# A change to a kernel

A Trainium2 kernel in Tile for eight cores. Each change is traced through the code before it is run; then its result is given, and at the end why.

## The inputs

From the reference program:

~~~python
kernel_name = 'mk_decoder_preln_d1_seqx_r4_36b8fe'
~~~

The reference program's inputs, by name, type and shape, before any split over the cores:

~~~text
x: bfloat16 [32, 256, 256]
ctx_768: bfloat16 [32, 77, 192]
L0_attn_Wq: bfloat16 [64, 256]
L0_attn_Wk: bfloat16 [64, 256]
L0_attn_Wphi: bfloat16 [64]
L0_attn_Wy_w: bfloat16 [256, 256]
L0_attn_Wy_b: bfloat16 [256]
L0_attn_We_w: bfloat16 [256, 64]
L0_attn_We_b: bfloat16 [256]
L0_xattn_Wq: bfloat16 [256, 256]
L0_xattn_bq: bfloat16 [256]
L0_xattn_Wk: bfloat16 [192, 256]
L0_xattn_bk: bfloat16 [256]
L0_xattn_Wv: bfloat16 [192, 256]
L0_xattn_bv: bfloat16 [256]
L0_xattn_Wo: bfloat16 [256, 256]
L0_xattn_bo: bfloat16 [256]
L0_ffn_Wr: bfloat16 [256, 8]
L0_ffn_br: bfloat16 [8]
L0_ffn_W1: bfloat16 [8, 256, 512]
L0_ffn_b1: bfloat16 [8, 512]
L0_ffn_W2: bfloat16 [8, 512, 256]
L0_ffn_b2: bfloat16 [8, 256]
~~~

## The kernel

This version passes the check below.

~~~python
import numpy as np
import ml_dtypes
import concourse.tile as tile
from concourse import mybir
BF = mybir.dt.bfloat16
F32 = mybir.dt.float32
ALU = mybir.AluOpType
AF = mybir.ActivationFunctionType
AX = mybir.AxisListType
CORES = ("core_a", "core_b", "hbm")
NB = 4
C = 256
A = 64
NK = 77
CH = 16
WP = 64
NCL = 4
NPOOL = 8
def input_shard_spec():
    return {"x": (CORES, None, None), "ctx_768": (CORES, None, None)}
def _np_consts():
    ident = np.eye(128, dtype=np.float32)
    gm = np.zeros((128, 128), np.float32)
    for g in range(2):
        gm[g * 64:(g + 1) * 64, g::2] = 1.0
    hm = np.zeros((128, 8), np.float32)
    for h in range(8):
        hm[h * 16:(h + 1) * 16, h] = 1.0
    negE = np.zeros((128, 16, NK), np.float32)
    for h in range(16):
        negE[h, h, :] = -1.0
    selE = np.zeros((128, 8, 128), np.float32)
    for e in range(8):
        selE[e, e, :] = 1.0
    iota8 = np.tile(np.arange(8, dtype=np.float32), (128, 1))
    return ident, gm, hm, negE, selE, iota8
def kernel(tc, ins, outs):
    nc = tc.nc
    out = outs[0]
    V, S, G, T, SY = nc.vector, nc.scalar, nc.gpsimd, nc.tensor, nc.sync
    ident_n, gm_n, hm_n, negE_n, selE_n, iota_n = _np_consts()
    b16 = ml_dtypes.bfloat16
    def inl(name, arr, dt=b16):
        return nc.inline_tensor(np.ascontiguousarray(arr.astype(dt)), name=name)
    from contextlib import ExitStack
    with ExitStack() as st:
        E = st.enter_context
        cp = E(tc.sbuf_pool(name="const", bufs=1))
        wk = E(tc.sbuf_pool(name="work", bufs=2))
        zp = E(tc.sbuf_pool(name="zp", bufs=3))
        ep = E(tc.sbuf_pool(name="ep", bufs=3))
        etp = E(tc.sbuf_pool(name="etp", bufs=6))
        w3 = E(tc.sbuf_pool(name="w3", bufs=3))
        hp = E(tc.sbuf_pool(name="hp", bufs=1))
        p_tr = E(tc.psum_pool(name="p_tr", bufs=2))
        p_s = E(tc.psum_pool(name="p_s", bufs=1))
        p_a = E(tc.psum_pool(name="p_a", bufs=1))
        p_b = E(tc.psum_pool(name="p_b", bufs=1))
        p_y = E(tc.psum_pool(name="p_y", bufs=1))
        p_big = E(tc.psum_pool(name="p_big", bufs=2))
        def small(shape, dt, name, pool=None):
            return (pool or p_a).tile(shape, dt, name=name, tag="m")
        def cload(name, arr, shape, dt=BF, ndt=b16, eng=None):
            t = cp.tile(list(shape), dt, name=name)
            d = inl(name + "_d", arr, ndt)
            (eng or SY).dma_start(out=t[:], in_=d[:])
            return t
        ident = cload("ident", ident_n, (128, 128))
        identf = cload("identf", ident_n, (128, 128), F32, np.float32)
        xb = []
        for b in range(NB):
            t = cp.tile([128, 2, C], BF, name=f"xb{b}")
            SY.dma_start(out=t[:], in_=ins["x"][b].rearrange("(t p) c -> p t c", p=128))
            xb.append(t)
        wqk = cp.tile([128, C], BF, name="wqk")
        SY.dma_start(out=wqk[0:64, :], in_=ins["L0_attn_Wq"][:, :])
        SY.dma_start(out=wqk[64:128, :], in_=ins["L0_attn_Wk"][:, :])
        wy = cp.tile([128, 2, C], BF, name="wy")
        SY.dma_start(out=wy[:], in_=ins["L0_attn_Wy_w"][:, :].rearrange("(t p) c -> p t c", p=128))
        we = cp.tile([128, 2, 2, A], BF, name="we")
        for g in range(2):
            SY.dma_start(out=we[:, :, g, :], in_=ins["L0_attn_We_w"][:, :].rearrange("(t p) a -> p t a", p=128))
        wsel = cp.tile([128, WP], BF, name="wsel")
        V.memset(wsel[:], 0.0)
        SY.dma_start(out=wsel[0:64, 0:1], in_=ins["L0_attn_Wphi"][:].rearrange("(a o) -> a o", o=1))
        SY.dma_start(out=wsel[64:128, 1:2], in_=ins["L0_attn_Wphi"][:].rearrange("(a o) -> a o", o=1))
        yb = cp.tile([2, C], BF, name="yb")
        SY.dma_start(out=yb[0:1, :], in_=ins["L0_attn_Wy_b"][:].rearrange("(o c) -> o c", o=1))
        SY.dma_start(out=yb[1:2, :], in_=ins["L0_attn_We_b"][:].rearrange("(o c) -> o c", o=1))
        gm = cload("gm", gm_n, (128, 128))
        hm = cload("hm", hm_n, (128, 8))
        negE = cload("negE", negE_n, (128, 16, NK))
        selE = cload("selE", selE_n, (128, 8, 128))
        iota8 = cload("iota8", iota_n, (128, 8), F32, np.float32)
        xwq = cp.tile([128, 2, C], BF, name="xwq")
        SY.dma_start(out=xwq[:], in_=ins["L0_xattn_Wq"][:, :].rearrange("(t p) c -> p t c", p=128))
        xwk = cp.tile([96, 2, C], BF, name="xwk")
        SY.dma_start(out=xwk[:], in_=ins["L0_xattn_Wk"][:, :].rearrange("(t p) c -> p t c", p=96))
        xwv = cp.tile([96, 2, C], BF, name="xwv")
        SY.dma_start(out=xwv[:], in_=ins["L0_xattn_Wv"][:, :].rearrange("(t p) c -> p t c", p=96))
        xwo = cp.tile([128, 2, C], BF, name="xwo")
        SY.dma_start(out=xwo[:], in_=ins["L0_xattn_Wo"][:, :].rearrange("(t p) c -> p t c", p=128))
        cols = cp.tile([128, 3, 2], BF, name="cols")
        for k, nm in enumerate(("L0_xattn_bq", "L0_xattn_bk", "L0_xattn_bv")):
            for t_ in range(2):
                SY.dma_start(out=cols[:, k, t_:t_ + 1], in_=ins[nm][t_ * 128:(t_ + 1) * 128].rearrange("(p o) -> p o", o=1))
        bo = cp.tile([1, C], BF, name="bo")
        SY.dma_start(out=bo[:], in_=ins["L0_xattn_bo"][:].rearrange("(o c) -> o c", o=1))
        ctx = cp.tile([NK, NB, 192], BF, name="ctx")
        SY.dma_start(out=ctx[:], in_=ins["ctx_768"][:, :, :].rearrange("b k d -> k b d"))
        wr = cp.tile([128, 2, 8], BF, name="wr")
        SY.dma_start(out=wr[:], in_=ins["L0_ffn_Wr"][:, :].rearrange("(t p) e -> p t e", p=128))
        brr = cp.tile([128, 8], BF, name="brr")
        SY.dma_start(out=brr[:], in_=ins["L0_ffn_br"][:].rearrange("(o c) -> o c", o=1).to_broadcast([128, 8]))
        b2 = cp.tile([128, C], BF, name="b2")
        V.memset(b2[:], 0.0)
        SY.dma_start(out=b2[0:8, :], in_=ins["L0_ffn_b2"][:, :])
        w1 = cp.tile([128, 8, 2, 512], BF, name="w1")
        w2 = cp.tile([128, 8, 4, C], BF, name="w2")
        ones_row = cp.tile([2, 128], BF, name="ones_row")
        V.memset(ones_row[:], 1.0)
        cneg = cp.tile([128, 128], BF, name="cneg")
        V.memset(cneg[:], -0.5e-4)
        epsq = cp.tile([128, 1], F32, name="epsq")
        V.memset(epsq[:], 1e-8)
        epsln = cp.tile([128, 2], F32, name="epsln")
        V.memset(epsln[:], 1e-5)
        mhalf = cp.tile([128, 2], F32, name="mhalf")
        V.memset(mhalf[:], -0.5)
        mone = cp.tile([128, 1], F32, name="mone")
        V.memset(mone[:], -1.0)
        wqT = cp.tile([128, 2, 2, A], BF, name="wqT")
        wkT = cp.tile([128, 2, 2, A], BF, name="wkT")
        for cc in range(2):
            ps = small([128, 128], BF, "ps_w")
            T.transpose(ps[:], wqk[:, cc * 128:(cc + 1) * 128], ident[:])
            for g in range(2):
                V.tensor_copy(wqT[:, cc, g, :], ps[:, 0:64])
                V.tensor_copy(wkT[:, cc, g, :], ps[:, 64:128])
        wyT = cp.tile([128, 2, C], BF, name="wyT")
        for dt_ in range(2):
            for cc in range(2):
                ps = small([128, 128], BF, "ps_w")
                T.transpose(ps[:], wy[:, dt_, cc * 128:(cc + 1) * 128], ident[:])
                V.tensor_copy(wyT[:, cc, dt_ * 128:(dt_ + 1) * 128], ps[:])
        weT = cp.tile([128, C], BF, name="weT")
        for ct in range(2):
            ps = small([128, 128], BF, "ps_w")
            T.transpose(ps[:], we[:, ct].rearrange("p g a -> p (g a)"), ident[:])
            V.tensor_copy(weT[:, ct * 128:(ct + 1) * 128], ps[:])
        ball = cp.tile([128, C], F32, name="ball")
        ps = small([128, C], F32, "ps_w")
        T.matmul(ps[:], lhsT=cneg[:], rhs=weT[:], start=True, stop=False)
        T.matmul(ps[:], lhsT=ones_row[0:2, 0:128], rhs=yb[:], start=False, stop=True)
        V.tensor_copy(ball[:], ps[:])
        colsf = cp.tile([128, 3, 2], F32, name="colsf")
        V.tensor_copy(colsf[:], cols[:])
        bqs = cp.tile([128, 2], F32, name="bqs")
        V.tensor_scalar(out=bqs[:], in0=cols[:, 0, :], scalar1=0.25, scalar2=None, op0=ALU.mult)
        bo2 = cp.tile([128, C], BF, name="bo2")
        V.memset(bo2[:], 0.0)
        one0 = cp.tile([128, 128], BF, name="one0")
        V.memset(one0[:], 0.0)
        V.memset(one0[0:1, :], 1.0)
        mqs, ohs = [], []
        for k in range(2):
            mqs.append(cp.tile([128, 128], BF, name=f"mq{k}"))
            V.memset(mqs[k][:], 0.0)
            ohs.append(cp.tile([128, 128], BF, name=f"oh{k}"))
            V.memset(ohs[k][:], 0.0)
        ps = small([1, C], F32, "ps_w")
        for cc in range(2):
            T.matmul(ps[:], lhsT=cols[:, 2, cc:cc + 1], rhs=xwo[:, cc, :], start=(cc == 0), stop=False)
        T.matmul(ps[:], lhsT=ones_row[0:1, 0:1], rhs=bo[:], start=False, stop=True)
        V.tensor_copy(bo2[0:1, :], ps[:])
        def layernorm(src, dst, nm):
            st_ = wk.tile([128, 6], F32, name=f"st{nm}", tag="ln_st")
            mv = wk.tile([128, 2], F32, name=f"mv{nm}", tag="ln_mv")
            rs = wk.tile([128, 1], F32, name=f"rs{nm}", tag="ln_rs")
            mr = wk.tile([128, 1], F32, name=f"mr{nm}", tag="ln_mr")
            V.bn_stats(out=st_[:], in_=src)
            V.bn_aggr(out=mv[:], in_=st_[:])
            G.tensor_tensor(out=rs[:], in0=mv[:, 1:2], in1=epsln[:, 0:1], op=ALU.add)
            G.tensor_tensor(out=rs[:], in0=rs[:], in1=mhalf[:, 0:1], op=ALU.pow)
            G.tensor_tensor(out=mr[:], in0=mv[:, 0:1], in1=rs[:], op=ALU.mult)
            G.tensor_tensor(out=mr[:], in0=mr[:], in1=mone[:], op=ALU.mult)
            G.tensor_scalar(out=dst, in0=src, scalar1=rs[:, 0:1], scalar2=mr[:, 0:1], op0=ALU.mult, op1=ALU.add)
        def transp(src, pool=None):
            ps = small([128, 2, 128], BF, "ps_t", pool)
            for cc in range(2):
                T.transpose(ps[:, cc, :], src[:, cc * 128:(cc + 1) * 128], ident[:])
            return ps
        kbd = {}
        vaug = {}
        qkv = {}
        x1s = {}
        sTs = {}
        eTs = {}
        every = [nc.dram_tensor(f"every{n}", [8, 128, C], BF) for n in range(2 * NB)]
        def stage_w(e):
            SY.dma_start(out=w1[:, e], in_=ins["L0_ffn_W1"][e].rearrange("(t p) f -> p t f", p=128))
            SY.dma_start(out=w2[:, e], in_=ins["L0_ffn_W2"][e].rearrange("(t p) c -> p t c", p=128))
            r = wk.tile([128, 512], BF, name="w1row", tag="w1row")
            SY.dma_start(out=r[:], in_=ins["L0_ffn_W1"][e, 255:256, :].to_broadcast([128, 512]))
            yield
            yield
            V.tensor_tensor(out=w1[:, e], in0=w1[:, e], in1=r[:, None, :].to_broadcast([128, 2, 512]), op=ALU.subtract)
            SY.dma_start(out=w1[127:128, e, 1, :], in_=ins["L0_ffn_b1"][e:e + 1, :])
            yield
        def stage_kv(b):
            ps = small([96, 2, NK + 1], BF, "ps_c", p_y)
            for t_ in range(2):
                T.transpose(ps[:, t_, 0:NK], ctx[:, b, t_ * 96:(t_ + 1) * 96], ident[0:NK, 0:NK])
            yield
            cT = wk.tile([96, 2, NK], BF, name="cT")
            V.tensor_copy(cT[:], ps[:, :, 0:NK])
            kT = wk.tile([128, 2, NK], BF, name="kT")
            ps_ = small([128, 2 * NK + C], F32, "ps_k", p_y)
            ps = ps_[:, 0:2 * NK].rearrange("p (h k) -> p h k", k=NK)
            for hh in range(2):
                for t_ in range(2):
                    T.matmul(ps[:, hh, :], lhsT=xwk[:, t_, hh * 128:(hh + 1) * 128], rhs=cT[:, t_, :], start=(t_ == 0), stop=(t_ == 1))
            psv = ps_[0:NK, 2 * NK:2 * NK + C]
            for t_ in range(2):
                T.matmul(psv, lhsT=cT[:, t_, :], rhs=xwv[:, t_, :], start=(t_ == 0), stop=(t_ == 1))
            yield
            for hh in range(2):
                V.tensor_scalar(out=kT[:, hh, :], in0=ps[:, hh, :], scalar1=colsf[:, 1, hh:hh + 1], scalar2=None, op0=ALU.add)
            va = wk.tile([NK, 16, 17], BF, name="va")
            V.memset(va[:, :, 16:17], 1.0)
            V.tensor_copy(va[:, :, 0:16], psv.rearrange("k (h d) -> k h d", d=16))
            vaug[b] = va
            yield
            kb = wk.tile([128, 2, 8, NK], BF, name="kbd")
            for hh in range(2):
                G.tensor_tensor(out=kb[:, hh], in0=kT[:, hh, None, :].to_broadcast([128, 8, NK]),
                                in1=hm[:, :, None].to_broadcast([128, 8, NK]), op=ALU.mult)
                yield
            kbd[b] = kb
        def stage_a(b):
            xT = wk.tile([128, 2, 2, 128], BF, name="xT1")
            xns = []
            for t_ in range(2):
                xn = wk.tile([128, C], BF, name="xn1")
                layernorm(xb[b][:, t_, :], xn[:], "1")
                xns.append(xn)
            yield
            yield
            for t_ in range(2):
                ps = transp(xns[t_], p_y)
                yield
                V.tensor_copy(xT[:, :, t_, :], ps[:])
            xf = xT[:].rearrange("p c t n -> p c (t n)")
            psqk = small([128, 2, C], F32, "ps_q", p_y)
            psq, psk = psqk[:, 0, :], psqk[:, 1, :]
            for cc in range(2):
                T.matmul(psq, lhsT=wqT[:, cc].rearrange("p g a -> p (g a)"), rhs=xf[:, cc, :], start=(cc == 0), stop=(cc == 1))
            for cc in range(2):
                T.matmul(psk, lhsT=wkT[:, cc].rearrange("p g a -> p (g a)"), rhs=xf[:, cc, :], start=(cc == 0), stop=(cc == 1))
            yield
            qf = wk.tile([128, 128], F32, name="qf")
            kk = wk.tile([128, C], BF, name="kk")
            V.tensor_copy(kk[:], psk)
            for g in range(2):
                V.tensor_copy(qf[g * 64:(g + 1) * 64, :], psq[g * 64:(g + 1) * 64, :].rearrange("p (i g) -> p i g", g=2)[:, :, g])
            vy = wk.tile([128, 2, C], BF, name="vy")
            qkv[b] = (qf, kk, vy)
            ps = small([128, 2, C], F32, "ps_vy", p_y)
            for jt in range(2):
                for cc in range(2):
                    T.matmul(ps[:, jt, :], lhsT=xf[:, cc, jt * 128:(jt + 1) * 128], rhs=wyT[:, cc, :], start=(cc == 0), stop=(cc == 1))
            yield
            V.tensor_tensor(out=vy[:], in0=ps[:], in1=ball[:, None, :].to_broadcast([128, 2, C]), op=ALU.add)
        NU = 2 * NB
        NCK = 64 // CH
        zs, es = {}, {}
        def make_z(c):
            n, ck = divmod(c, NCK)
            b, u = divmod(n, 2)
            qf, kk, _ = qkv[b]
            p0 = u * 64 + ck * CH
            z = zp.tile([128, CH, C], BF, name="z")
            zs[c] = z
            nd = (CH - NPOOL) // 4
            for st_ in range(4):
                if st_ * 4 < NPOOL:
                    h = st_ * 4
                    G.tensor_tensor(out=z[:, h:h + 4, :], in0=kk[:, None, :].to_broadcast([128, 4, C]),
                                    in1=qf[:, p0 + h:p0 + h + 4, None].to_broadcast([128, 4, C]), op=ALU.add)
                for h in range(NPOOL + st_ * nd, NPOOL + (st_ + 1) * nd):
                    V.tensor_scalar(out=z[:, h, :], in0=kk[:], scalar1=qf[:, p0 + h:p0 + h + 1], scalar2=0.0, op0=ALU.add, op1=ALU.max)
                if st_ == 3:
                    V.tensor_scalar(out=z[:, 0:NPOOL, :], in0=z[:, 0:NPOOL, :], scalar1=0.0, scalar2=None, op0=ALU.max)
                yield
        def sqrt(c):
            z = zs.pop(c)
            e = ep.tile([128, CH, 2, 128], BF, name="e")
            es[c] = e
            S.activation(e[:].rearrange("p a b c -> p (a b c)"), z[:].rearrange("p a b -> p (a b)"), AF.Sqrt, bias=epsq[:, 0:1])
        def el_pe(n, k):
            if k == 0:
                sTs[n] = p_s.tile([128, 2, 128 + WP], F32, name="sT")
                eTs[n] = []
            ck, g4 = divmod(k, CH // 4)
            if g4 == 0:
                eTs[n].append(etp.tile([128, CH, 2, 128], BF, name="eT"))
            e, eT, sT = es[n * NCK + ck], eTs[n][ck], sTs[n]
            tr = p_tr.tile([128, 4, 2, 128], BF, name="tr")
            for kk_ in range(4):
                h = g4 * 4 + kk_
                pl = ck * CH + h
                for jh in range(2):
                    T.transpose(tr[:, kk_, jh, :], e[:, h, jh, :], ident[:])
                    T.matmul(sT[:, jh, 2 * pl:2 * pl + WP], lhsT=e[:, h, jh, :], rhs=wsel[:], start=True, stop=True)
            def evac():
                V.tensor_copy(eT[:, g4 * 4:g4 * 4 + 4].rearrange("p a b c -> p (a b c)"), tr[:].rearrange("p a b c -> p (a b c)"))
            return evac
        def el(n):
            ev = None
            for k in range(16):
                e2 = el_pe(n, k)
                if ev:
                    ev()
                ev = e2
                if k < 15:
                    yield
            ev()
            yield
        def stage_sm(n):
            b, u = divmod(n, 2)
            sS = wk.tile([128, 2, 128], F32, name="sS")
            V.tensor_copy(sS[:], sTs[n][:, :, 0:128])
            sI = small([128, 2, 128], F32, "sI")
            for jh in range(2):
                T.transpose(sI[:, jh, :], sS[:, jh, :], identf[:])
            yield
            nm = wk.tile([128, 1], F32, name="nm")
            V.tensor_reduce(out=nm[:], in_=sI[:].rearrange("p a b -> p (a b)"), axis=AX.X, op=ALU.max, negate=True)
            ex = wk.tile([128, 2, 128], BF, name="ex")
            den = wk.tile([128, 1], F32, name="den")
            S.activation(ex[:].rearrange("p a b -> p (a b)"), sI[:].rearrange("p a b -> p (a b)"), AF.Exp, bias=nm[:, 0:1], accum_out=den[:])
            yield "exp"
            rden = wk.tile([128, 1], F32, name="rden")
            V.tensor_scalar(out=rden[:], in0=den[:], scalar1=1e-9, scalar2=None, op0=ALU.add)
            V.reciprocal(out=rden[:], in_=rden[:])
            xTp = small([128, 2, 128], BF, "xTp")
            for jh in range(2):
                T.transpose(xTp[:, jh, :], ex[:, jh, :], ident[:])
            yield
            exT = wk.tile([128, 2, 128 + WP], BF, name="exT")
            V.memset(exT[:, :, 128:128 + WP], 0.0)
            V.tensor_copy(exT[:, :, 0:128], xTp[:])
            pe = small([128, 128 + WP], F32, "pe")
            for pl in range(64):
                for jh in range(2):
                    T.matmul(pe[:, 2 * pl:2 * pl + WP], lhsT=eTs[n][pl // CH][:, pl % CH, jh, :], rhs=exT[:, jh, 2 * pl:2 * pl + WP], start=(jh == 0), stop=(jh == 1))
                if pl % 16 == 15:
                    yield
            vy = qkv[b][2]
            E2 = wk.tile([128, 128], BF, name="E2")
            V.tensor_tensor(out=E2[:], in0=pe[:, 0:128], in1=gm[:], op=ALU.mult)
            ps = small([128, C], F32, "ps_o")
            for jh in range(2):
                T.matmul(ps[:], lhsT=exT[:, jh, 0:128], rhs=vy[:, jh, :], start=(jh == 0), stop=False)
            T.matmul(ps[:], lhsT=E2[:], rhs=weT[:], start=False, stop=True)
            yield
            x1 = w3.tile([128, C], F32, name="x1")
            V.scalar_tensor_tensor(out=x1[:], in0=ps[:], scalar=rden[:, 0:1], in1=xb[b][:, u, :], op0=ALU.mult, op1=ALU.add)
            x1s[n] = x1
            xn = wk.tile([128, C], BF, name="xn2")
            layernorm(x1[:], xn[:], "2")
            yield
            yield
            pt = transp(xn)
            yield
            xT = wk.tile([128, 2, 128], BF, name="xT2")
            V.tensor_copy(xT[:], pt[:])
            ps = small([128, 2, 128], F32, "ps_xq")
            for hh in range(2):
                for cc in range(2):
                    T.matmul(ps[:, hh, :], lhsT=xwq[:, cc, hh * 128:(hh + 1) * 128], rhs=xT[:, cc, :], start=(cc == 0), stop=(cc == 1))
            yield
            qT = wk.tile([128, 2, 128], BF, name="qT")
            for hh in range(2):
                V.tensor_scalar(out=qT[:, hh, :], in0=ps[:, hh, :], scalar1=0.25, scalar2=bqs[:, hh:hh + 1], op0=ALU.mult, op1=ALU.add)
            mq = mqs[n % 2]
            for hh in range(2):
                pss = []
                for h4 in range(2):
                    ps = p_big.tile([128, 4, NK], F32, name="ps_sm", tag="big")
                    T.matmul(ps[:], lhsT=qT[:, hh, :], rhs=kbd[b][:, hh, h4 * 4:h4 * 4 + 4, :], start=True, stop=True)
                    pss.append(ps)
                yield
                for h4 in range(2):
                    V.tensor_reduce(out=mq[:, hh * 8 + h4 * 4:hh * 8 + h4 * 4 + 4], in_=pss[h4][:], axis=AX.X, op=ALU.max)
            ps = small([128, 128], BF, "ps_mt")
            T.transpose(ps[:], mq[:], ident[:])
            yield
            mT = wk.tile([128, 128], BF, name="mT")
            V.tensor_copy(mT[:], ps[:])
            yield "exp"
            PT = hp.tile([NK, 16, 128], BF, name="PT")
            for h4 in range(4):
                ps = p_big.tile([NK, 4, 128], F32, name="ps_sT", tag="big")
                for k in range(4):
                    h = h4 * 4 + k
                    T.matmul(ps[:, k, :], lhsT=kbd[b][:, h // 8, h % 8, :], rhs=qT[:, h // 8, :], start=True, stop=False)
                    T.matmul(ps[:, k, :], lhsT=negE[:, h, :], rhs=mT[:], start=False, stop=True)
                S.activation(PT[:, h4 * 4:h4 * 4 + 4, :], ps[:], AF.Exp)
                yield
            yield "done"
            ps = p_big.tile([128, 16, 17], F32, name="ps_av", tag="big")
            for h in range(16):
                T.matmul(ps[:, h, :], lhsT=PT[:, h, :], rhs=vaug[b][:, h, :], start=True, stop=True)
            yield
            rd = wk.tile([128, 16], F32, name="rd")
            V.reciprocal(out=rd[:], in_=ps[:, :, 16])
            at = wk.tile([128, C], BF, name="at")
            V.tensor_tensor(out=at[:].rearrange("p (h d) -> p h d", d=16), in0=ps[:, :, 0:16],
                            in1=rd[:, :, None].to_broadcast([128, 16, 16]), op=ALU.mult)
            pt = transp(at, p_b)
            yield
            aT = wk.tile([128, 2, 128], BF, name="aT")
            V.tensor_copy(aT[:], pt[:])
            ps = small([128, C], F32, "ps_wo", p_b)
            for cc in range(2):
                T.matmul(ps[:], lhsT=aT[:, cc, :], rhs=xwo[:, cc, :], start=(cc == 0), stop=False)
            T.matmul(ps[:], lhsT=one0[:], rhs=bo2[:], start=False, stop=True)
            yield
            x2 = w3.tile([128, C], F32, name="x2")
            V.tensor_tensor(out=x2[:], in0=ps[:], in1=x1[:], op=ALU.add)
            xn = wk.tile([128, C], BF, name="xn3")
            layernorm(x2[:], xn[:], "3")
            yield
            yield
            pt = transp(xn, p_b)
            yield
            xT = wk.tile([128, 2, 128], BF, name="xT3")
            V.tensor_copy(xT[:], pt[:])
            V.memset(xn[:, 255:256], 1.0)
            ps = small([128, 8], F32, "ps_r", p_b)
            for cc in range(2):
                T.matmul(ps[:], lhsT=xT[:, cc, :], rhs=wr[:, cc, :], start=(cc == 0), stop=(cc == 1))
            yield
            lg = wk.tile([128, 8], F32, name="lg")
            V.tensor_tensor(out=lg[:], in0=ps[:], in1=brr[:], op=ALU.add)
            m8 = wk.tile([128, 8], F32, name="m8")
            i8 = wk.tile([128, 8], mybir.dt.uint32, name="i8")
            V.max_with_indices(out_max=m8[:], out_indices=i8[:], in_=lg[:])
            nm = wk.tile([128, 1], F32, name="rnm")
            V.tensor_scalar(out=nm[:], in0=m8[:, 0:1], scalar1=-1.0, scalar2=None, op0=ALU.mult)
            ifl = wk.tile([128, 1], F32, name="ifl")
            V.tensor_copy(ifl[:], i8[:, 0:1])
            oh = ohs[n % 2]
            V.tensor_scalar(out=oh[:, 0:8], in0=iota8[:], scalar1=ifl[:, 0:1], scalar2=None, op0=ALU.is_equal)
            pt = small([128, 2, 128], BF, "ps_t3", p_b)
            T.transpose(pt[:, 0, :], oh[:], ident[:])
            T.transpose(pt[:, 1, :], xn[:, 128:256], ident[:])
            yield
            oneT = wk.tile([128, 128], BF, name="oneT")
            V.tensor_copy(oneT[:], pt[:, 0, :])
            V.tensor_copy(xT[:, 1, :], pt[:, 1, :])
            mb = hp.tile([128, 8, 128], BF, name="mb")
            xm = hp.tile([128, 8, 2, 128], BF, name="xm")
            pms = []
            for e4 in range(2):
                pm = p_big.tile([128, 4, 128], F32, name="ps_mb", tag="big")
                for k in range(4):
                    T.matmul(pm[:, k, :], lhsT=selE[:, e4 * 4 + k, :], rhs=oneT[:], start=True, stop=True)
                pms.append(pm)
            yield
            for e4 in range(2):
                V.tensor_copy(mb[:, e4 * 4:e4 * 4 + 4, :], pms[e4][:])
                yield
            for e in range(8):
                V.tensor_tensor(out=xm[:, e], in0=xT[:], in1=mb[:, e, None, :].to_broadcast([128, 2, 128]), op=ALU.mult)
                if e % 4 == 3:
                    yield
            yield "gelu"
            hT = hp.tile([128, 8, 4, 128], BF, name="hT")
            for e in range(8):
                ph = p_big.tile([128, 4, 128], F32, name="ph", tag="big")
                for ft in range(4):
                    for cc in range(2):
                        T.matmul(ph[:, ft, :], lhsT=w1[:, e, cc, ft * 128:(ft + 1) * 128], rhs=xm[:, e, cc, :], start=(cc == 0), stop=(cc == 1))
                S.activation(hT[:, e], ph[:], AF.Gelu)
                yield
            yield "done"
            pr = wk.tile([128, 8], F32, name="pr")
            sm = wk.tile([128, 1], F32, name="sm")
            S.activation(pr[:], lg[:], AF.Exp, bias=nm[:, 0:1], accum_out=sm[:])
            yield "done"
            wgt = wk.tile([128, 1], F32, name="wgt")
            V.reciprocal(out=wgt[:], in_=sm[:])
            y = small([128, C], F32, "y", p_y)
            T.matmul(y[:], lhsT=oneT[:], rhs=b2[:], start=True, stop=False)
            for e in range(8):
                for ft in range(4):
                    T.matmul(y[:], lhsT=hT[:, e, ft, :], rhs=w2[:, e, ft, :], start=False, stop=(e == 7 and ft == 3))
                if e % 2:
                    yield
            ob = wk.tile([128, C], BF, name="ob")
            V.scalar_tensor_tensor(out=ob[:], in0=y[:], scalar=wgt[:, 0:1], in1=x2[:], op0=ALU.mult, op1=ALU.add)
            ev = every[n]
            with tc.collective(replica_groups=[list(range(8))], shared_outs=[ev[:]], sems=1) as cc:
                (recv,) = cc.sems
                inc = cc.remote_dma_broadcast_einops(ev[:], ob[:], remote_sem=recv, repeat="R p f -> S R p f")
                cc.wait_inc(recv, inc, acquire=[ev[:]])
            ov = out[:, :, :].rearrange("(r b) (t p) c -> b t r p c", b=NB, p=128)
            SY.dma_start(out=ov[b, u], in_=ev[:])
            yield
        def go(g):
            for r in g:
                yield
                if r is not None:
                    return
        def chain(*gs):
            for g in gs:
                yield from g
        def take(it, k=1):
            for _ in range(k):
                next(it, None)
        def drain(it):
            for _ in it:
                pass
        E_ = mybir.EngineType
        with tc.manual_schedule(engines={E_.Activation, E_.DVE, E_.PE, E_.Pool}):
            drain(stage_a(0))
            for c in range(2):
                drain(make_z(c))
                sqrt(c)
            for c in (2, 3):
                drain(make_z(c))
            units, els = {}, {0: el(0)}
            for n in range(NU + 3):
                bg = []
                if n - 1 in units:
                    bg.append((go(units[n - 1]), 14))
                if n - 2 in units:
                    bg.append((go(units[n - 2]), 15))
                q = []
                if n - 3 in units:
                    q.append(go(units[n - 3]))
                if n % 2 == 0 and n < NU:
                    q.append(stage_kv(n // 2))
                    if n // 2 + 1 < NB:
                        q.append(stage_a(n // 2 + 1))
                bg.append((chain(*q), 18))
                if n < 2:
                    bg.append((chain(*[stage_w(e) for e in range(n * 4, n * 4 + 4)]), 12))
                nel = 16 if n == 0 else 16 - NCL
                if n < NU:
                    bg.insert(0, (els[n], nel))
                zg = None
                if n + 1 < NU:
                    zg = chain(make_z(4 * n + 4), make_z(4 * n + 5))
                cnt = [0] * len(bg)
                for k in range(16):
                    if n < NU:
                        if k == 0:
                            sqrt(4 * n + 2)
                            sqrt(4 * n + 3)
                    for i, (g, m) in enumerate(bg):
                        want = -(-(k + 1) * m // 16)
                        take(g, want - cnt[i])
                        cnt[i] = want
                    if zg is not None:
                        take(zg, 1 if k < 8 else 0)
                        if k == 6:
                            sqrt(4 * n + 4)
                        if k == 12:
                            sqrt(4 * n + 5)
                for g, _ in bg:
                    drain(g)
                zg = eg = iter(())
                if n + 1 < NU:
                    zg = chain(make_z(4 * n + 6), make_z(4 * n + 7))
                    eg = els[n + 1] = el(n + 1)
                if n < NU:
                    units[n] = stage_sm(n)
                    take(units[n])
                steps = 0
                for w in (n - 2, n - 1):
                    if w in units:
                        for _ in go(units[w]):
                            take(zg)
                            if steps % 2 and steps < 2 * NCL:
                                take(eg)
                            steps += 1
                if n - 2 in units:
                    drain(go(units[n - 2]))
                if n < NU:
                    drain(go(units[n]))
                drain(zg)
                if n + 1 < NU:
                    take(eg, NCL - min(steps // 2, NCL))
~~~

## The check

Each version is built for the chip and then run in the instruction-level simulator with its race detector on. The run must end, and the outputs must be finite and agree with the reference within bounds. A version can fail by a data race, a semaphore race, a deadlock, NaN or inf, wrong values, a read of memory that it has not written, or a refusal by the build. The simulator fills memory that was never written with NaN and refuses most reads of bytes that still belong to an earlier tile. Tile gives a tile its slot at its first write; tiles of one tag take their slots in the order in which the code first writes them, while other ready work may be reordered; a deadlock over slots is found when the kernel is built.

## Change 1, to the kernel above

~~~diff
--- before.py
+++ after.py
@@ -13,8 +13,9 @@
 A = 64
 NK = 77
 CH = 16
-WP = 64
+WP = 32
 NCL = 4
+ACT_GROUPS = (1, 3, 6, 10, 14)
 NPOOL = 8
 def input_shard_spec():
     return {"x": (CORES, None, None), "ctx_768": (CORES, None, None)}
@@ -54,6 +55,9 @@
         hp = E(tc.sbuf_pool(name="hp", bufs=1))
         p_tr = E(tc.psum_pool(name="p_tr", bufs=2))
         p_s = E(tc.psum_pool(name="p_s", bufs=1))
+        sy = p_s.tile([128, 512], F32, name="sy")
+        sT = sy[:, 0:256].rearrange("p (h i) -> p h i", h=2)
+        y = sy[:, 256:512]
         p_a = E(tc.psum_pool(name="p_a", bufs=1))
         p_b = E(tc.psum_pool(name="p_b", bufs=1))
         p_y = E(tc.psum_pool(name="p_y", bufs=1))
@@ -127,8 +131,6 @@
         V.memset(epsln[:], 1e-5)
         mhalf = cp.tile([128, 2], F32, name="mhalf")
         V.memset(mhalf[:], -0.5)
-        mone = cp.tile([128, 1], F32, name="mone")
-        V.memset(mone[:], -1.0)
         wqT = cp.tile([128, 2, 2, A], BF, name="wqT")
         wkT = cp.tile([128, 2, 2, A], BF, name="wkT")
         for cc in range(2):
@@ -177,14 +179,13 @@
             st_ = wk.tile([128, 6], F32, name=f"st{nm}", tag="ln_st")
             mv = wk.tile([128, 2], F32, name=f"mv{nm}", tag="ln_mv")
             rs = wk.tile([128, 1], F32, name=f"rs{nm}", tag="ln_rs")
-            mr = wk.tile([128, 1], F32, name=f"mr{nm}", tag="ln_mr")
             V.bn_stats(out=st_[:], in_=src)
             V.bn_aggr(out=mv[:], in_=st_[:])
             G.tensor_tensor(out=rs[:], in0=mv[:, 1:2], in1=epsln[:, 0:1], op=ALU.add)
             G.tensor_tensor(out=rs[:], in0=rs[:], in1=mhalf[:, 0:1], op=ALU.pow)
-            G.tensor_tensor(out=mr[:], in0=mv[:, 0:1], in1=rs[:], op=ALU.mult)
-            G.tensor_tensor(out=mr[:], in0=mr[:], in1=mone[:], op=ALU.mult)
-            G.tensor_scalar(out=dst, in0=src, scalar1=rs[:, 0:1], scalar2=mr[:, 0:1], op0=ALU.mult, op1=ALU.add)
+            yield
+            yield
+            V.tensor_scalar(out=dst, in0=src, scalar1=mv[:, 0:1], scalar2=rs[:, 0:1], op0=ALU.subtract, op1=ALU.mult)
         def transp(src, pool=None):
             ps = small([128, 2, 128], BF, "ps_t", pool)
             for cc in range(2):
@@ -239,13 +240,16 @@
             kbd[b] = kb
         def stage_a(b):
             xT = wk.tile([128, 2, 2, 128], BF, name="xT1")
-            xns = []
+            xns, lns = [], []
             for t_ in range(2):
                 xn = wk.tile([128, C], BF, name="xn1")
-                layernorm(xb[b][:, t_, :], xn[:], "1")
                 xns.append(xn)
-            yield
-            yield
+                lns.append(layernorm(xb[b][:, t_, :], xn[:], "1"))
+            for _ in zip(*lns):
+                yield
+            for g in lns:
+                for _ in g:
+                    pass
             for t_ in range(2):
                 ps = transp(xns[t_], p_y)
                 yield
@@ -282,38 +286,44 @@
             z = zp.tile([128, CH, C], BF, name="z")
             zs[c] = z
             nd = (CH - NPOOL) // 4
+            cut = (0, 3, 6, NPOOL, NPOOL)
             for st_ in range(4):
-                if st_ * 4 < NPOOL:
-                    h = st_ * 4
-                    G.tensor_tensor(out=z[:, h:h + 4, :], in0=kk[:, None, :].to_broadcast([128, 4, C]),
-                                    in1=qf[:, p0 + h:p0 + h + 4, None].to_broadcast([128, 4, C]), op=ALU.add)
+                h, k = cut[st_], cut[st_ + 1] - cut[st_]
+                if k:
+                    G.tensor_tensor(out=z[:, h:h + k, :], in0=kk[:, None, :].to_broadcast([128, k, C]),
+                                    in1=qf[:, p0 + h:p0 + h + k, None].to_broadcast([128, k, C]), op=ALU.add)
                 for h in range(NPOOL + st_ * nd, NPOOL + (st_ + 1) * nd):
                     V.tensor_scalar(out=z[:, h, :], in0=kk[:], scalar1=qf[:, p0 + h:p0 + h + 1], scalar2=0.0, op0=ALU.add, op1=ALU.max)
                 if st_ == 3:
                     V.tensor_scalar(out=z[:, 0:NPOOL, :], in0=z[:, 0:NPOOL, :], scalar1=0.0, scalar2=None, op0=ALU.max)
                 yield
-        def sqrt(c):
-            z = zs.pop(c)
-            e = ep.tile([128, CH, 2, 128], BF, name="e")
-            es[c] = e
-            S.activation(e[:].rearrange("p a b c -> p (a b c)"), z[:].rearrange("p a b -> p (a b)"), AF.Sqrt, bias=epsq[:, 0:1])
+        def sqrt(c, half):
+            if half == 0:
+                es[c] = ep.tile([128, CH, 2, 128], BF, name="e")
+            h = slice(half * CH // 2, (half + 1) * CH // 2)
+            S.activation(es[c][:, h].rearrange("p a b c -> p (a b c)"), zs[c][:, h].rearrange("p a b -> p (a b)"), AF.Sqrt, bias=epsq[:, 0:1])
         def el_pe(n, k):
             if k == 0:
-                sTs[n] = p_s.tile([128, 2, 128 + WP], F32, name="sT")
                 eTs[n] = []
             ck, g4 = divmod(k, CH // 4)
             if g4 == 0:
                 eTs[n].append(etp.tile([128, CH, 2, 128], BF, name="eT"))
-            e, eT, sT = es[n * NCK + ck], eTs[n][ck], sTs[n]
+            e, eT = es[n * NCK + ck], eTs[n][ck]
             tr = p_tr.tile([128, 4, 2, 128], BF, name="tr")
             for kk_ in range(4):
                 h = g4 * 4 + kk_
                 pl = ck * CH + h
+                w = min(WP, 128 - 2 * pl)
                 for jh in range(2):
                     T.transpose(tr[:, kk_, jh, :], e[:, h, jh, :], ident[:])
-                    T.matmul(sT[:, jh, 2 * pl:2 * pl + WP], lhsT=e[:, h, jh, :], rhs=wsel[:], start=True, stop=True)
+                    T.matmul(sT[:, jh, 2 * pl:2 * pl + w], lhsT=e[:, h, jh, :], rhs=wsel[:, 0:w], start=True, stop=True)
             def evac():
-                V.tensor_copy(eT[:, g4 * 4:g4 * 4 + 4].rearrange("p a b c -> p (a b c)"), tr[:].rearrange("p a b c -> p (a b c)"))
+                dst = eT[:, g4 * 4:g4 * 4 + 4].rearrange("p a b c -> p (a b c)")
+                src = tr[:].rearrange("p a b c -> p (a b c)")
+                if k in ACT_GROUPS:
+                    S.copy(dst.bitcast(F32), src.bitcast(F32))
+                else:
+                    V.tensor_copy(dst, src)
             return evac
         def el(n):
             ev = None
@@ -329,7 +339,7 @@
         def stage_sm(n):
             b, u = divmod(n, 2)
             sS = wk.tile([128, 2, 128], F32, name="sS")
-            V.tensor_copy(sS[:], sTs[n][:, :, 0:128])
+            V.tensor_copy(sS[:], sT)
             sI = small([128, 2, 128], F32, "sI")
             for jh in range(2):
                 T.transpose(sI[:, jh, :], sS[:, jh, :], identf[:])
@@ -347,18 +357,18 @@
             for jh in range(2):
                 T.transpose(xTp[:, jh, :], ex[:, jh, :], ident[:])
             yield
-            exT = wk.tile([128, 2, 128 + WP], BF, name="exT")
-            V.memset(exT[:, :, 128:128 + WP], 0.0)
-            V.tensor_copy(exT[:, :, 0:128], xTp[:])
-            pe = small([128, 128 + WP], F32, "pe")
+            exT = wk.tile([128, 2, 128], BF, name="exT")
+            V.tensor_copy(exT[:], xTp[:])
+            pe = small([128, 128], F32, "pe")
             for pl in range(64):
+                w = min(WP, 128 - 2 * pl)
                 for jh in range(2):
-                    T.matmul(pe[:, 2 * pl:2 * pl + WP], lhsT=eTs[n][pl // CH][:, pl % CH, jh, :], rhs=exT[:, jh, 2 * pl:2 * pl + WP], start=(jh == 0), stop=(jh == 1))
+                    T.matmul(pe[:, 2 * pl:2 * pl + w], lhsT=eTs[n][pl // CH][:, pl % CH, jh, :], rhs=exT[:, jh, 2 * pl:2 * pl + w], start=(jh == 0), stop=(jh == 1))
                 if pl % 16 == 15:
                     yield
             vy = qkv[b][2]
             E2 = wk.tile([128, 128], BF, name="E2")
-            V.tensor_tensor(out=E2[:], in0=pe[:, 0:128], in1=gm[:], op=ALU.mult)
+            V.tensor_tensor(out=E2[:], in0=pe[:], in1=gm[:], op=ALU.mult)
             ps = small([128, C], F32, "ps_o")
             for jh in range(2):
                 T.matmul(ps[:], lhsT=exT[:, jh, 0:128], rhs=vy[:, jh, :], start=(jh == 0), stop=False)
@@ -368,9 +378,7 @@
             V.scalar_tensor_tensor(out=x1[:], in0=ps[:], scalar=rden[:, 0:1], in1=xb[b][:, u, :], op0=ALU.mult, op1=ALU.add)
             x1s[n] = x1
             xn = wk.tile([128, C], BF, name="xn2")
-            layernorm(x1[:], xn[:], "2")
-            yield
-            yield
+            yield from layernorm(x1[:], xn[:], "2")
             pt = transp(xn)
             yield
             xT = wk.tile([128, 2, 128], BF, name="xT2")
@@ -430,9 +438,7 @@
             x2 = w3.tile([128, C], F32, name="x2")
             V.tensor_tensor(out=x2[:], in0=ps[:], in1=x1[:], op=ALU.add)
             xn = wk.tile([128, C], BF, name="xn3")
-            layernorm(x2[:], xn[:], "3")
-            yield
-            yield
+            yield from layernorm(x2[:], xn[:], "3")
             pt = transp(xn, p_b)
             yield
             xT = wk.tile([128, 2, 128], BF, name="xT3")
@@ -492,15 +498,13 @@
             yield "done"
             wgt = wk.tile([128, 1], F32, name="wgt")
             V.reciprocal(out=wgt[:], in_=sm[:])
-            y = small([128, C], F32, "y", p_y)
-            T.matmul(y[:], lhsT=oneT[:], rhs=b2[:], start=True, stop=False)
+            T.matmul(y, lhsT=oneT[:], rhs=b2[:], start=True, stop=False)
             for e in range(8):
                 for ft in range(4):
-                    T.matmul(y[:], lhsT=hT[:, e, ft, :], rhs=w2[:, e, ft, :], start=False, stop=(e == 7 and ft == 3))
-                if e % 2:
-                    yield
+                    T.matmul(y, lhsT=hT[:, e, ft, :], rhs=w2[:, e, ft, :], start=False, stop=(e == 7 and ft == 3))
+                yield
             ob = wk.tile([128, C], BF, name="ob")
-            V.scalar_tensor_tensor(out=ob[:], in0=y[:], scalar=wgt[:, 0:1], in1=x2[:], op0=ALU.mult, op1=ALU.add)
+            V.scalar_tensor_tensor(out=ob[:], in0=y, scalar=wgt[:, 0:1], in1=x2[:], op0=ALU.mult, op1=ALU.add)
             ev = every[n]
             with tc.collective(replica_groups=[list(range(8))], shared_outs=[ev[:]], sems=1) as cc:
                 (recv,) = cc.sems
@@ -528,49 +532,44 @@
             drain(stage_a(0))
             for c in range(2):
                 drain(make_z(c))
-                sqrt(c)
+                sqrt(c, 0)
+                sqrt(c, 1)
             for c in (2, 3):
                 drain(make_z(c))
             units, els = {}, {0: el(0)}
             for n in range(NU + 3):
                 bg = []
+                if n < NU:
+                    bg.append((els[n], 16 if n == 0 else 16 - NCL, 0))
                 if n - 1 in units:
-                    bg.append((go(units[n - 1]), 14))
+                    bg.append((go(units[n - 1]), 14, 0))
                 if n - 2 in units:
-                    bg.append((go(units[n - 2]), 15))
-                q = []
+                    bg.append((go(units[n - 2]), 15, 0))
                 if n - 3 in units:
-                    q.append(go(units[n - 3]))
+                    bg.append((go(units[n - 3]), 9, 5))
                 if n % 2 == 0 and n < NU:
-                    q.append(stage_kv(n // 2))
+                    q = [stage_kv(n // 2)]
                     if n // 2 + 1 < NB:
                         q.append(stage_a(n // 2 + 1))
-                bg.append((chain(*q), 18))
+                    bg.append((chain(*q), 13, 0))
                 if n < 2:
-                    bg.append((chain(*[stage_w(e) for e in range(n * 4, n * 4 + 4)]), 12))
-                nel = 16 if n == 0 else 16 - NCL
+                    bg.append((chain(*[stage_w(e) for e in range(n * 4, n * 4 + 4)]), 12, 0))
+                if n + 1 < NU:
+                    bg.append((chain(make_z(4 * n + 4), make_z(4 * n + 5)), 12, 0))
+                sq = {}
                 if n < NU:
-                    bg.insert(0, (els[n], nel))
-                zg = None
+                    sq = {0: [(2, 0)], 1: [(2, 1)], 2: [(3, 0)], 3: [(3, 1)]}
                 if n + 1 < NU:
-                    zg = chain(make_z(4 * n + 4), make_z(4 * n + 5))
+                    sq.update({6: [(4, 0)], 8: [(4, 1)], 12: [(5, 0)], 14: [(5, 1)]})
                 cnt = [0] * len(bg)
                 for k in range(16):
-                    if n < NU:
-                        if k == 0:
-                            sqrt(4 * n + 2)
-                            sqrt(4 * n + 3)
-                    for i, (g, m) in enumerate(bg):
-                        want = -(-(k + 1) * m // 16)
+                    for c, h in sq.get(k, ()):
+                        sqrt(4 * n + c, h)
+                    for i, (g, m, k0) in enumerate(bg):
+                        want = max(0, -(-(k + 1 - k0) * m // (16 - k0)))
                         take(g, want - cnt[i])
                         cnt[i] = want
-                    if zg is not None:
-                        take(zg, 1 if k < 8 else 0)
-                        if k == 6:
-                            sqrt(4 * n + 4)
-                        if k == 12:
-                            sqrt(4 * n + 5)
-                for g, _ in bg:
+                for g, _, _ in bg:
                     drain(g)
                 zg = eg = iter(())
                 if n + 1 < NU:
~~~

### Trace

1. Hunks in order.
- WP goes from 64 to 32; ACT_GROUPS = (1,3,6,10,14) is new.
- p_s now holds one permanent tile `sy` [128,512] F32 (2 KiB, one bank). `sT` is columns 0:256 and `y` is columns 256:512.
- `mone` and `mr` go. `layernorm` becomes a generator with two yields and a Vector apply reading `mv` and `rs`.
- `stage_a` runs two layernorms through `zip`.
- `make_z` cuts its Pool part at 0,3,6,8,8.
- `sqrt` works in halves, and `zs` is not popped.
- `el_pe` clips w; `evac` uses `S.copy` for ACT_GROUPS.
- `stage_sm` reads `sT`; `exT` and `pe` shrink to 128 columns.
- The y group writes `sy`, with a yield per expert.
- The driver gets new rates, start offsets and a dict `sq` of sqrt times.

2. Clipped widths. pl=0 writes columns 0:32, pl=48 writes 96:128 (w=32), pl=63 writes 126:128 (w=2). The ascending order leaves columns 2pl and 2pl+1 final, and every column of `sT` and `pe` is written. In `pe`, jh=0 starts and jh=1 adds on the same columns with nothing between. `wsel[:, 0:w]` fits 32 columns. This closes.

3. `make_z` and `S.copy`. Pool writes rows 0:3, 3:6 and 6:8, and Vector writes the other eight and takes the max at st_=3, so all 16 rows exist. The z chain has 12 steps over 16: z(4n+4) is done at k=4 (sqrt at 6) and z(4n+5) at k=9 (sqrt at 12), so no chunk is read early. `S.copy` reads PSUM as fp32 and writes SBUF as fp32, 512 words each side. The packed values are square roots of at least 1e-8, so no word is a NaN or a subnormal. Legal.

4. PSUM space: p_tr 2, p_s 1, p_a 1, p_b 1, p_y 1, p_big 2, eight banks. It fits.

5. Do the e slots still turn over, now that some evacuations sit on ACT? Take n=0. The prologue writes e(0) and e(1). `sq` gives sqrt(2,0) at k=0, sqrt(2,1) at k=1, sqrt(3,0) at k=2. `ep` has bufs=3, so e(3), first written by sqrt(3,0), needs e(0)'s slot. The last reader of e(0) is el_pe(0,3), ck=0 and g4=3.
 The element generator runs one step per k at n=0:
- k=1: el_pe(1), then evac(0) on Vector.
- k=2: `sqrt(4 * n + c, h)` comes first in the loop body, so sqrt(3,0) is traced; then el_pe(2) and evac(1).
- k=3: el_pe(3), which writes tr(3).
 1 is in ACT_GROUPS, so evac(1) is an `S.copy` traced after sqrt(3,0) on ACT. `p_tr` has bufs=2; tr(1) is freed by evac(1), and tr(3) waits for that if it has to take tr(1)'s slot.
 The circle, in that case: sqrt(3,0) waits for el_pe(0,3) to finish with e(0); el_pe(0,3) waits for tr(1); tr(1) waits for the copy of group 1; that copy stands behind sqrt(3,0) in the ACT queue. The Trainium skill's PSUM page states that the ScalarE queue is strict FIFO. `tc.manual_schedule(engines={E_.Activation, E_.DVE, E_.PE, E_.Pool})` names ACT among its engines; if traced order is kept there and tr(3) has no slot but tr(1)'s, no instruction can break the circle. Before the change every evacuation was on Vector, so sqrt(3) could wait on ACT without holding tr.

6. Does the same happen at later n? For n≥1 four element steps were taken ahead, so e(4n) has its last reader traced before sqrt(4n+3,0). e(4n+1) is needed back at k=6; by k=5 the steps reach el index 8, past index 7. At n=0, k=6, sqrt(4,0) waits for el_pe(7), which needs evac(5), a Vector copy. Only the k=2 case closes a circle here.

7. Layernorm tags. `ln_mv` and `ln_rs` live in `wk` with bufs=2, and `mv` is now held across two yields until `V.tensor_scalar(out=dst, ...)`. Can three be open? Take n=2.
- units[1] at rate 14: after k=5, 6 steps; at k=6, ceil(7·14/16)=7. Steps 1 to 6 are xTp, four pe quarters and ps_o. Step 7, at k=6, opens layernorm "2" and writes its mv. Its apply is step 9, at k=9.
- q at rate 13: stage_kv has five yields, reached at k=4; step 6 comes at k=6 and opens both of stage_a(2)'s layernorms. q is later in `bg` than units[1].
 So the mv order at k=6 is: layernorm "2", stage_a first, stage_a second. The third `V.bn_aggr(out=mv[:], ...)` needs the slot of layernorm "2" or that of stage_a first; the last reader of each is a Vector apply, traced at k=9 and at k=8, behind that bn_aggr on Vector. The Vector queue is also strict FIFO by the skill's PSUM page, and `tc.manual_schedule` names DVE among its engines; if traced order is kept there, this is a circle, at n=2. Formerly a layernorm ran whole in one step, so a later one never preceded the release.

8. Shared bank `sy`. Is the y group open while element matmuls use `start=True` there? In iteration n=3, units[0] has passed its last "done", so its bg entry (9, 5) does the y matmuls: one step at k=5, two by k=6. els[3] takes a step at k=6 first (5 then 6 wanted), issuing `T.matmul(sT[...], start=True)` on all 128 partitions of that bank. The Trainium skill's PSUM page says a first-matmul flag clears the written bits of the whole 2 KiB bank on the quadrants written. The next y matmul with `start=False` then overwrites columns 256:512 instead of adding, and the b2 term and expert 0 are lost. On a chip the result would be wrong, for units 0 to 4.

9. Vector reading `y` or `sT` beside PE writes in the same bank is within one tile, so Tile serializes it; that is no race. `mb`, `oneT` and `hT` are unchanged in writer and reader.

10. Weighing. Steps 5 and 7 each give a slot cycle fixed by traced order, to be found at build, before any value exists. Step 8 shows only in a run that gets that far, so it ranks behind; it would come first only if ACT and Vector work could be moved past the blocked instructions. The printed lines do not show the scheduler's internals, but naming those engines points to kept order. Forecast: the build reports a deadlock, most likely at sqrt(3,0) against the ACT copy of group 1.

Verdict before the run: it deadlocks (chance of passing: 2 in 100).

### Result

The version deadlocked.

~~~text
concourse.bass_interp.DeadlockException: Deadlock detected!
Tile mv1_1885 (needed by I-1888, InstBNStatsAggregate from kernel.py::183) is waiting for a slot of tag 'ln_mv' of pool 'work' (bufs=2); all of that tag's slots are held by mv1_1878, mv2_1862.
If the tiles on a line above must be live at the same time, raise bufs= for their tag or give some of them another tag.
Core 0, ins I-1889, InstTensorTensor from kernel.py::184 deadlocked waiting for instruction I-1888, InstBNStatsAggregate from kernel.py::183 to complete in instruction I-1889
Core 0, ins I-1890, InstTensorTensor from kernel.py::185 deadlocked waiting for instruction I-1889, InstTensorTensor from kernel.py::184 to complete in instruction I-1890
Core 0, ins I-1891, InstTensorTensor from kernel.py::293 deadlocked waiting for instruction I-1890, InstTensorTensor from kernel.py::185 to start in instruction I-1891
Core 0, ins I-1892, InstTensorScalarPtr from kernel.py::296 deadlocked waiting for instruction I-1888, InstBNStatsAggregate from kernel.py::183 to start in instruction I-1892
Core 0, ins I-1893, InstTensorScalarPtr from kernel.py::296 deadlocked waiting for instruction I-1892, InstTensorScalarPtr from kernel.py::296 to start in instruction I-1893
Core 0, ins I-1895, InstTensorTensor from kernel.py::452 deadlocked waiting for instruction I-1893, InstTensorScalarPtr from kernel.py::296 to start in instruction I-1895
Core 0, ins I-1898, InstMax from kernel.py::455 deadlocked waiting for instruction I-1895, InstTensorTensor from kernel.py::452 to complete in instruction I-1898
Core 0, ins I-1899, InstMaxIndex from kernel.py::455 deadlocked waiting for instruction I-1895, InstTensorTensor from kernel.py::452 to complete in instruction I-1899
Core 0, ins I-1899, InstMaxIndex from kernel.py::455 deadlocked waiting for instruction I-1898, InstMax from kernel.py::455 to complete in instruction I-1899
Core 0, ins I-1901, InstTensorScalarPtr from concourse/kernels
~~~

## Trying a fix

Step 7: mv1_1885, needed by I-1888, waits while mv1_1878 and mv2_1862 hold both `ln_mv` slots. `ln_mv` and `ln_rs` need tags per layernorm. Step 8's interleaved `start=True` and step 5's early sqrt(3,0), absent from the cut message, are mended too.

~~~diff
--- before.py
+++ after.py
@@ -178,6 +178,6 @@
         def layernorm(src, dst, nm):
             st_ = wk.tile([128, 6], F32, name=f"st{nm}", tag="ln_st")
-            mv = wk.tile([128, 2], F32, name=f"mv{nm}", tag="ln_mv")
-            rs = wk.tile([128, 1], F32, name=f"rs{nm}", tag="ln_rs")
+            mv = wk.tile([128, 2], F32, name=f"mv{nm}", tag=f"ln_mv{nm}")
+            rs = wk.tile([128, 1], F32, name=f"rs{nm}", tag=f"ln_rs{nm}")
             V.bn_stats(out=st_[:], in_=src)
             V.bn_aggr(out=mv[:], in_=st_[:])
@@ -503,5 +503,4 @@
                 for ft in range(4):
                     T.matmul(y, lhsT=hT[:, e, ft, :], rhs=w2[:, e, ft, :], start=False, stop=(e == 7 and ft == 3))
-                yield
             ob = wk.tile([128, C], BF, name="ob")
             V.scalar_tensor_tensor(out=ob[:], in0=y, scalar=wgt[:, 0:1], in1=x2[:], op0=ALU.mult, op1=ALU.add)
@@ -559,5 +558,5 @@
                 sq = {}
                 if n < NU:
-                    sq = {0: [(2, 0)], 1: [(2, 1)], 2: [(3, 0)], 3: [(3, 1)]}
+                    sq = {0: [(2, 0)], 1: [(2, 1)], 4: [(3, 0)], 5: [(3, 1)]}
                 if n + 1 < NU:
                     sq.update({6: [(4, 0)], 8: [(4, 1)], 12: [(5, 0)], 14: [(5, 1)]})
~~~

Each layernorm kind now has two slots, enough for the pair in `stage_a`; the small added tiles take less than `exT` gave up. Without a yield inside the y group, no `sT` matmul can clear its bits midway. At k=4, sqrt(3,0) follows el_pe(0,3) and the copy of group 1, while e(3) is first read at index 12. A further slot circle or bank fault that the deadlock hid remains the main risk. Chance of passing: 84 in 100.

The patched version passed the check.

The patched version passes; it was not run on a chip. The `ln_mv` and `ln_rs` tags cure the reported circle. No run tested the other two hunks alone: "early sqrt(3,0)" as a fault was a guess, since the first build was not stopped there, and the y hunk rests on step 8's rule. They give up the yield per expert and sqrt(3) at k=2 and k=3.

## Why change 1 failed

A slot is free only after the last access to its tile, here by its last reader. When the last reader of each of the tag's slots stands behind the waiting write in Vector's traced order, and that order is kept, as under `tc.manual_schedule` here, nothing can free one. Here the third `bn_aggr` (I-1888) waits for one of the two `ln_mv` slots, and the applies that would free them, that of layernorm "2" and that of stage_a's first, are traced after it on Vector. The message shows that the build kept the traced order there: I-1892, a later Vector instruction, waits for I-1888 to start. The kernel before the change ran each layernorm whole in one call, so every reader was traced before the next layernorm's first write.

On a chip. The build stops while the instructions are being ordered, so no program exists and nothing reaches a chip.

The trace in hindsight. Step 7 has the reported pair, but step 10 ranked another cause first. False: step 10's "most likely at sqrt(3,0)" and its "each give a slot cycle" (step 5's did not stop the build), and step 6's "Only the k=2 case closes a circle". The printed part of the message lists no ACT instruction and only the one slot wait, with sqrt(3,0) still at k=2. Step 5 rested on tr(3) having to take tr(1)'s slot; evac(2) is a Vector copy, since 2 is not in `ACT_GROUPS`, and can free tr(2)'s slot instead. Step 3's "The z chain has 12 steps" is a slip: two `make_z` have eight yields, and 12 is the rate; its k=4 and k=9 hold.

Step 8, the y group split by yields in the bank of `sT`, was never run to its values. Its counts hold, and the skill's PSUM page supports it. The patched version keeps the shared bank but issues the whole y group in one step, so its pass does not show what the split group would have given.

To carry over. When a helper that ran whole becomes a generator with yields, count how many callers can hold its tagged tiles open at once against bufs, and check whether the freeing reader is held, directly or through other waits, behind the waiting write on an engine whose order is kept.
